# A change to a kernel

A Trainium2 kernel in raw Bass. Each change is traced through the code before it is run; then its result is given, and at the end why.

## The inputs

From the reference program:

~~~python
kernel_name = 'mk_seq_preln_d1_jaxref_r4_5ad24f'
_drawn_inputs = setup_inputs
def setup_inputs(seed: int=0):
    np.random.seed(seed)
    _w = jnp.asarray
    def _L0_attn_setup():
        import jax, jax.numpy as jnp
        import numpy as np
        EMB = 256
        HEADS = 16
        key = jax.random.key(seed)
        ks = jax.random.split(key, 6)
        s = 1.0 / np.sqrt(EMB)
        x = jax.random.normal(ks[0], (2, 512, EMB), dtype=jnp.float32)
        Wk = jax.random.normal(ks[1], (EMB, EMB), dtype=jnp.float32) * s
        Wq = jax.random.normal(ks[2], (EMB, EMB), dtype=jnp.float32) * s
        Wv = jax.random.normal(ks[3], (EMB, EMB), dtype=jnp.float32) * s
        Wo = jax.random.normal(ks[4], (EMB, EMB), dtype=jnp.float32) * s
        bo = jax.random.normal(ks[5], (EMB,), dtype=jnp.float32) * s
        return {'x': x, 'Wk': Wk, 'Wq': Wq, 'Wv': Wv, 'Wo': Wo, 'bo': bo}
    _L0_attn_in = _L0_attn_setup()
    def _L0_ffn_setup():
        import jax, jax.numpy as jnp
        import numpy as np
        B, T, D = (4, 512, 256)
        H, DH, E, SEL = (8, 64, 5, 2)
        def _topk_mask(logits, k):
            _, idx = jax.lax.top_k(logits, k)
            return jnp.sum(jax.nn.one_hot(idx, logits.shape[-1], dtype=logits.dtype), axis=-2)
        key = jax.random.key(seed)
        ks = jax.random.split(key, 7)
        s = 0.02
        x = jax.random.normal(ks[0], (B, T, D), dtype=jnp.float32)
        Wq = jax.random.normal(ks[1], (D, H * DH), dtype=jnp.float32) * s
        Wk = jax.random.normal(ks[2], (D, H * DH), dtype=jnp.float32) * s
        Ws = jax.random.normal(ks[3], (D, H * E), dtype=jnp.float32) * s
        Wd = jax.random.normal(ks[4], (D, H * E), dtype=jnp.float32) * s
        Wv = jax.random.normal(ks[5], (E, D, DH), dtype=jnp.float32) * s
        Wo = jax.random.normal(ks[6], (E, DH, D), dtype=jnp.float32) * s
        return {'x': x, 'Wq': Wq, 'Wk': Wk, 'Ws': Ws, 'Wd': Wd, 'Wv': Wv, 'Wo': Wo}
    _L0_ffn_in = _L0_ffn_setup()
    _d = {'L0_attn_x': _L0_attn_in['x'], 'L0_attn_Wk': _L0_attn_in['Wk'], 'L0_attn_Wq': _L0_attn_in['Wq'], 'L0_attn_Wv': _L0_attn_in['Wv'], 'L0_attn_Wo': _L0_attn_in['Wo'], 'L0_attn_bo': _L0_attn_in['bo'], 'L0_ffn_Wq': _L0_ffn_in['Wq'], 'L0_ffn_Wk': _L0_ffn_in['Wk'], 'L0_ffn_Ws': _L0_ffn_in['Ws'], 'L0_ffn_Wd': _L0_ffn_in['Wd'], 'L0_ffn_Wv': _L0_ffn_in['Wv'], 'L0_ffn_Wo': _L0_ffn_in['Wo']}
    _x0 = _d['L0_attn_x']
    _d['L0_attn_x'] = jax.random.normal(jax.random.fold_in(jax.random.key(seed), 1), (32, 512, 256), dtype=_x0.dtype)
    del _x0
    return _d
def setup_inputs(seed=0):
    import zlib
    import numpy as np
    out = dict(_drawn_inputs(seed))
    spreads = {}
    factors = {'L0_attn_Wk': 2.908,
     'L0_attn_Wq': 2.859,
     'L0_ffn_Wq': 8.0,
     'L0_ffn_Wk': 8.0,
     'L0_ffn_Ws': 6.204,
     'L0_ffn_Wd': 5.668,
     'L0_ffn_Wv': 2.857,
     'L0_ffn_Wo': 2.765}
    for name, (base, spread) in spreads.items():
        noise = np.random.default_rng([zlib.crc32(name.encode()), seed]).standard_normal(out[name].shape)
        drawn = base * np.exp(spread * noise) if base else spread * noise
        out[name] = jnp.asarray(drawn.astype(out[name].dtype))
    for name, factor in factors.items():
        out[name] = (out[name] * factor).astype(out[name].dtype)
    return out
~~~

## The kernel

This version passes the check below. Parts that the changes do not touch are left out, as marked.

~~~python
from contextlib import ExitStack
import numpy as np
import concourse.bass as bass
from concourse import mybir
NB, T, D = 32, 512, 256
F32, BF, F32R = mybir.dt.float32, mybir.dt.bfloat16, mybir.dt.float32r
ALU, ACT, AX = mybir.AluOpType, mybir.ActivationFunctionType, mybir.AxisListType
A_FROM, E_FROM, V_FROM = 0, 6, 7
F_FROM, X_FROM, U_FROM = 30, 35, 36
MIX, MIX_MORE = (33, 37, 40, 43), (34, 38, 42, 43)
PERIOD, FIRST, BEYOND = 16, -20, 64
SPLIT = 12
PLACE = {
    "front": [(28, 1), (29, 1), (32, 1), (33, 1), (34, 2), (37, 1), (40, 1), (40, 2)],
    "tx": [(-16, 2), (-15, 2)],
    "tn": [(26, 2), (26, 2)],
    "pj": [(-14, 1), (-13, 1), (-12, 1), (-11, 2)],
    "v": [(-12, 2), (-10, 2), (-7, 2), (-4, 2)],
    "wo": [(23, 0), (23, 1)],
    "gates": [(29, 2), (30, 1), (30, 2), (31, 1)],
    "fo": [(57, 1), (58, 1)],
    "tu": [(54, 1), (54, 1), (54, 2)],
    "sums": [(39, 1), (43, 1), (47, 0), (51, 0)],
    "tro": [(39 + 4 * p, 2) for p in range(4)],
    "trs": [(39 + 4 * p, 2) for p in range(4)],
    "mx": [(4 + 4 * j, 1) for j in range(4)],
    "fmx": [(34, 1), (37, 2), (41, 2), (45, 2)],
}
HOLD = {"mx": 0.5, "fmx": 0.5}
def banks():
    order = sorted((r % PERIOD, s, list(PLACE).index(name), i)
                   for name, places in PLACE.items() for i, (r, s) in enumerate(places))
    free, chosen = [0, 0], {}
    for turn in range(2):
        for r, s, kind, i in order:
            name = list(PLACE)[kind]
            now = 2 * (r + PERIOD * turn) + s
            if name == "fo":
                free = [max(free[0], free[1], now) + 1] * 2
                continue
            k = min((0, 1), key=lambda k: (max(free[k], now), free[k]))
            free[k] = max(free[k], now) + HOLD.get(name, 1)
            chosen[name, i] = k
    return chosen
BANK = banks()
THREE = ((0, 0), (1, 0), (0, 1))
class Waits:
    def __init__(self, e):
        self.e, self.seen = e, {}
    def wait_ge(self, sem, value):
        if value > self.seen.get(sem, 0):
            self.e.wait_ge(sem, value)
            self.seen[sem] = value
class Count(dict):
    def __missing__(self, key):
        return 0
    def up(self, key):
        self[key] += 1
        return self[key]
def program(nc, t):
    nb = t["nb"]
    ctx = ExitStack()
    with ctx:
        def sb(name, shape, dt=F32):
            return ctx.enter_context(nc.sbuf_tensor("s_" + name, shape, dt))
        def sem(name):
            return ctx.enter_context(nc.semaphore("m_" + name))
        def dram(name, shape, dt):
            return nc.dram_tensor("w_" + name, shape, dt, kind="Internal").ap()
# ... lines 70 to 75 left out
        wo = sb("wo", [128, 2, 256])
# ... lines 77 to 80 left out
        fo = sb("fo", [128, 5, 256])
# ... lines 82 to 100 left out
        ont = sb("ont", [128, 2, 512])
# ... lines 102 to 125 left out
        pmax = ctx.enter_context(nc.psum_tensor("pmax", [128, 1024], F32))
        pexp = ctx.enter_context(nc.psum_tensor("pexp", [128, 1024], F32))
        oa = ctx.enter_context(nc.psum_tensor("oa", [128, 512], F32))
        of = ctx.enter_context(nc.psum_tensor("of", [128, 512], F32))
        bank = [ctx.enter_context(nc.psum_tensor(f"bank{i}", [128, 512], F32)) for i in range(2)]
# ... lines 131 to 139 left out
        def at(q, r):
            d = q - r
            return d // PERIOD if d % PERIOD == 0 and 0 <= d < PERIOD * nb else None
        def within(q, first, n):
            for k in range(n):
                if (b := at(q, first + k)) is not None:
                    return b, k
            return None, 0
        def due(q, s, name, i):
            r, slot = PLACE[name][i]
            return at(q, r) if slot == s else None
        def spot(name, i):
            r, slot = PLACE[name][i]
            return r + slot // 2
# ... lines 154 to 159 left out
        def wait_values(w, pair):
            if pair < ours:
                w.wait_ge(m["fv"], 9 * (pair + 1))
            else:
                w.wait_ge(m["lv"], 9 * (pair - ours + 1))
        def wait_products(w, pair):
            if pair < ours:
                w.wait_ge(m["um"], 4 * (pair + 1))
            else:
                w.wait_ge(m["lu"], mixed[pair, 1] - 1)
        def two_parts(b, k4):
            return fh[:, 0, :, :] if b == 0 and k4 % 2 else pt[:, :, :]
        def rows(b):
            return xa[:, b % 3, :, :]
        triples = range(FIRST, PERIOD * (nb - 1) + BEYOND)
        late = PERIOD * (nb - 1) + V_FROM + 16
        def sync_program(e):
            w = Waits(e)
            def load(b):
                if b:
                    w.wait_ge(m["tpx"], 2 * b)
                if b >= 3:
                    w.wait_ge(m["tpn"], 2 * (b - 2))
                e.dma_start(xn[:, :, :], t["x"][b].rearrange("(c p) n -> p c n", p=128)).then_inc(m["x"], 16)
            def load_again(b):
                if b >= 3:
                    w.wait_ge(m["out"], 16 * (b - 2))
                e.dma_start(rows(b), t["x"][b].rearrange("(c p) n -> p c n", p=128)).then_inc(m[f"xr{b % 3}"], 16)
            def store(b):
                w.wait_ge(m["resf"], 4 * (b + 1))
                if b:
                    w.wait_ge(m["out"], 16 * b)
                e.dma_start(t["out"][b].rearrange("(c p) n -> p c n", p=128), rows(b)).then_inc(m["out"], 16)
            def parts_out(b, k4):
                k = 4 * b + k4
                c, z = divmod(k4, 2)
                w.wait_ge(m["lo"], k + 1)
                if k >= 2:
                    w.wait_ge(m[f"pw{z}"], 16 * (k // 2))
                if b >= 2:
                    w.wait_ge(m[f"pi{c}"], 128 * (b - 1))
                e.dma_start(parts[b % 2, c, z].rearrange("s p n -> p s n"),
                            two_parts(b, k4).bitcast(F32)).then_inc(m[f"pw{z}"], 16)
# ... lines 203 to 215 left out
            def maxima_out(b, j):
                k = 4 * b + j
                w.wait_ge(m["ml"], k + 1)
                if k:
                    w.wait_ge(m["mw"], 16 * k)
                if k >= 2:
                    w.wait_ge(m["mr"], 32 * (k - 1))
                e.dma_start(rows_a[k % 2], mrow[:, :].bitcast(F32)).then_inc(m["mw"], 16)
            def maxima_in(b, j):
                k = 4 * b + j
                w.wait_ge(m["mw"], 16 * (k + 1))
                if k:
                    w.wait_ge(m["mr"], 32 * k)
                if b:
                    w.wait_ge(m["ae"], 32 * (b - 1) + 8 * j + 8)
                src = rows_a[k % 2].rearrange("(g i c) n -> g i (c n)", g=2, i=2)
                for g in range(2):
                    e.dma_start(qs[64 * g + 48:64 * g + 49, 2 * j:2 * j + 2, :].bitcast(F32),
                                src[g:g + 1]).then_inc(m["mr"], 16)
            def expert_maxima_out(b, p):
                pair = 4 * b + p
                w.wait_ge(m["mfr"], pair + 1)
                if pair:
                    w.wait_ge(m["fw"], 16 * pair)
                if pair >= 2:
                    w.wait_ge(m["fr"], 32 * (pair - 1))
                e.dma_start(rows_f[pair % 2], frow[:, :].bitcast(F32)).then_inc(m["fw"], 16)
            def expert_maxima_in(b, p):
                pair = 4 * b + p
                w.wait_ge(m["fw"], 16 * (pair + 1))
                w.wait_ge(m["init"], 1)
                if pair:
                    w.wait_ge(m["fr"], 32 * pair)
                if pair >= 2:
                    w.wait_ge(m["fe"], 4 * (pair - 1))
                src = rows_f[pair % 2].rearrange("(u c) n -> u (c n)", u=2)
                for u in range(2):
                    e.dma_start(shift[64 * u:64 * u + 1, pair % 2, :].bitcast(F32), src[u:u + 1]).then_inc(m["fr"], 16)
            for q in triples:
# ... lines 255 to 275 left out
                for p in range(4):
                    if (b := at(q, spot("fmx", p))) is not None:
                        expert_maxima_out(b, p)
                if (b := at(q, -2)) is not None and b:
                    parts_in(b, 0, 0)
                    parts_in(b, 0, 1)
# ... lines 282 to 285 left out
                    if (b := at(q, spot("mx", j))) is not None:
                        maxima_in(b, j)
                for p in range(4):
                    if (b := at(q, spot("fmx", p))) is not None:
                        expert_maxima_in(b, p)
                for k4 in range(4):
                    if (b := at(q, spot("pj", k4))) is not None:
                        parts_out(b, k4)
                        if b == 0 and k4 == 1:
                            parts_in(0, 0, 0)
                            parts_in(0, 0, 1)
                if (b := at(q, 63)) is not None:
                    store(b)
                if (b := at(q, 16)) is not None:
                    load_again(b)
                if (b := at(q, -20)) is not None and b > 1:
                    load(b)
            for name in m:
                if name.startswith("w_"):
                    w.wait_ge(m[name], 32 if name == "w_fo" else 16)
            w.wait_ge(m["x"], 16 * nb)
            for i in range(3):
                if i < nb:
                    w.wait_ge(m[f"xr{i}"], 16 * len(range(i, nb, 3)))
            w.wait_ge(m["pw0"], 32 * nb)
            w.wait_ge(m["pw1"], 32 * nb)
            w.wait_ge(m["pi0"], 128 * nb)
            w.wait_ge(m["pi1"], 128 * nb)
            w.wait_ge(m["mw"], 16 * 4 * nb)
            w.wait_ge(m["mr"], 32 * 4 * nb)
            w.wait_ge(m["fw"], 16 * 4 * nb)
            w.wait_ge(m["fr"], 32 * 4 * nb)
            w.wait_ge(m["out"], 16 * nb)
        def tensor_program(e):
            w = Waits(e)
            free = {}
            def take(place, *gone):
                for name, value in free.get(place, ()):
                    w.wait_ge(m[name], value)
                free[place] = gone
                return bank[place] if place in (0, 1) else (pmax if place == "max" else pexp)
            def transpose_x(b, f):
                w.wait_ge(m["w_ident"], 16)
                w.wait_ge(m["na"], b + 1)
                bk = take(BANK["tx", f], ("xt", 2 * b + f + 1))
                for i in range(4):
                    r = e.transpose(bk[:, 128 * i:128 * i + 128], xn[:, i, 128 * f:128 * f + 128], ident[:, :])
                r.then_inc(m["tpx"], 1)
            def project(b, k4):
                c, z = divmod(k4, 2)
                w.wait_ge(m["w_wk" if z else "w_wq"], 16)
                w.wait_ge(m["xt"], 2 * (b + 1))
                bk = take(BANK["pj", k4], ("lo", 4 * b + k4 + 1))
                for f in range(2):
                    r = e.matmul(bk[:, :], (wq, wk)[z][:, f, 128 * c:128 * c + 128], xt[:, f, :],
                                 start=(f == 0), stop=(f == 1))
                r.then_inc(m["pj"], 1)
            def scores_max(b, i, qc):
                w.wait_ge(m[f"pi{i // 4}"], 128 * (b + 1))
                ps = take("max", ("mxa", 32 * b + 4 * i + qc + 1))
                for g in range(2):
                    r = e.matmul(ps[:, 512 * g:512 * g + 512], qs[64 * g:64 * g + 48, i, 128 * qc:128 * qc + 128],
                                 ks[64 * g:64 * g + 48, i, :], start=True, stop=True)
                r.then_inc(m["am"], 1)
            def transpose_max(b, j):
                w.wait_ge(m["mxa"], 32 * b + 8 * j + 8)
                bk = take(BANK["mx", j], ("ml", 4 * b + j + 1))
                e.transpose(bk[0:16, 0:128], mxa[:, (4 * b + j) % 2, :], ident[:, :]).then_inc(m["mt"], 1)
            def values(b, kc):
                w.wait_ge(m["w_wv"], 16)
                w.wait_ge(m["xt"], 2 * (b + 1))
                bk = take(BANK["v", kc], ("vev", 4 * b + kc + 1))
                for f in range(2):
                    r = e.matmul(bk[:, 0:256], xt[:, f, 128 * kc:128 * kc + 128], wv[:, f, :],
                                 start=(f == 0), stop=(f == 1))
                r.then_inc(m["av"], 1)
            def scores_exp(b, j, kc, y):
                i = 2 * j + y
                w.wait_ge(m["ginit"], 3)
                w.wait_ge(m["mr"], 32 * (4 * b + j + 1))
                ps = take("exp", ("exa", 32 * b + 8 * j + 2 * kc + y + 1))
                for g in range(2):
                    r = e.matmul(ps[:, 512 * g:512 * g + 512], ks[64 * g:64 * g + 49, i, 128 * kc:128 * kc + 128],
                                 qs[64 * g:64 * g + 49, i, :], start=True, stop=True)
                r.then_inc(m["ae"], 1)
            def attend(b, j, kc):
                step = 32 * b + 8 * j + 2 * kc
                w.wait_ge(m["exa"], step + 2)
                w.wait_ge(m["vev"], 4 * b + kc + 1)
                w.wait_ge(m["ginit"], 3)
                w.wait_ge(m["init"], 1)
                if kc == 0 and 4 * b + j:
                    w.wait_ge(m["ta"], 4 * b + j)
                for h in range(4):
                    r = e.matmul(oa[32 * h:32 * h + 17, :], v32[:, b % 2, kc, 4 * j + h, :],
                                 pa[:, (step + h // 2) % 3, 512 * (h % 2):512 * (h % 2) + 512],
                                 start=(kc == 0), stop=(kc == 3))
                r.then_inc(m["apv"], 1)
            def out_project(b, i2):
                w.wait_ge(m["w_wo"], 16)
                w.wait_ge(m["ont"], 2 * (b + 1))
                bk = take(BANK["wo", i2], ("resa", 2 * b + i2 + 1))
                for i in range(2):
                    for f in range(2):
                        tc = 2 * i2 + i
                        r = e.matmul(bk[:, 256 * i:256 * i + 256], ont[:, f, 128 * tc:128 * tc + 128], wo[:, f, :],
                                     start=(f == 0), stop=(f == 1))
                r.then_inc(m["wo"], 1)
            def transpose_n(b, f):
                w.wait_ge(m["nf"], b + 1)
                bk = take(BANK["tn", f], ("xfl", 2 * b + f + 1))
                for i in range(4):
                    r = e.transpose(bk[:, 128 * i:128 * i + 128], xn[:, i, 128 * f:128 * f + 128], ident[:, :])
                r.then_inc(m["tpn"], 1)
            def gates(b, i):
                w.wait_ge(m["wlo"], 3)
                w.wait_ge(m["xfl"], 2 * (b + 1))
                bk = take(BANK["gates", i], ("cmp", 4 * b + i + 1))
                for n, (x, y) in enumerate(THREE):
                    for f in range(2):
                        r = e.matmul(bk[:, 0:400], xf[:, x, f, 128 * i:128 * i + 128], fg[:, y, f, :],
                                     start=(n + f == 0), stop=(n + f == 3))
                r.then_inc(m["fg"], 1)
            def front(b, k8):
                p, z = divmod(k8, 2)
                w.wait_ge(m["wlo"], 3)
                w.wait_ge(m["xfl"], 2 * (b + 1))
                bk = take(BANK["front", k8], ("ff", 8 * b + k8 + 1))
                for n, (x, y) in enumerate(THREE):
                    for f in range(2):
                        r = e.matmul(bk[:, :], (fq, fk)[z][:, y, f, 128 * p:128 * p + 128], xf[:, x, f, :],
                                     start=(n + f == 0), stop=(n + f == 3))
                r.then_inc(m["fj"], 1)
            def expert_max(b, p, qc):
                pair, B = 4 * b + p, p % 2
                w.wait_ge(m["fhi"], 2 * pair + 2)
                ps = take("max", ("mxf", 4 * pair + qc + 1))
                for u in range(2):
                    r = e.matmul(ps[:, 512 * u:512 * u + 512], fh[64 * u:64 * u + 64, B, 0, 128 * qc:128 * qc + 128],
                                 fh[64 * u:64 * u + 64, B, 1, :], start=True, stop=True)
                r.then_inc(m["fm"], 1)
            def transpose_expert_max(b, p):
                pair = 4 * b + p
                w.wait_ge(m["mxf"], 4 * pair + 4)
                bk = take(BANK["fmx", p], ("mfr", pair + 1))
                e.transpose(bk[0:8, 0:128], mxf[:, pair % 2, :], ident[:, :]).then_inc(m["ft"], 1)
            def expert_exp(b, p, kc):
                pair = 4 * b + p
# ... lines 434 to 470 left out
            def transpose_outputs(b, p):
                pair = 4 * b + p
                w.wait_ge(m["osb"], pair + 1)
                bk = take(BANK["tro", p], ("ots", pair + 1))
                for i in range(4):
                    r = e.transpose(bk[:, 128 * i:128 * i + 128], osb[:, 128 * i:128 * i + 128], ident[:, :])
                r.then_inc(m["tro"], 1)
            def transpose_sums(b, p):
                pair = 4 * b + p
                w.wait_ge(m["ssb"], pair + 1)
                bk = take(BANK["trs", p], ("w2", pair + 1))
                for i in range(4):
                    r = e.transpose(bk[:, 128 * i:128 * i + 128], ssb[:, 128 * i:128 * i + 128], ident[:, :])
                r.then_inc(m["trs"], 1)
            def transpose_u(b, k3):
                if 4 * b + 3 >= ours:
# ... lines 487 to 496 left out
            def expert_out(b, g):
                w.wait_ge(m["w_fo"], 32)
                w.wait_ge(m["ut"], 3 * (b + 1))
                two = [take(i, ("resf", 4 * b + 2 * g + i + 1)) for i in range(2)]
                for x in range(5):
                    for i in range(2):
                        r = e.matmul(two[i][:, 0:256], ut[64 * i:64 * i + 64, 2 * x + g, :],
                                     fo[64 * i:64 * i + 64, x, :], start=(x == 0), stop=(x == 4))
                r.then_inc(m["fo"], 1)
            def keep_busy(times, n=256):
                w.wait_ge(m["w_wq"], 16)
                for _ in range(times):
                    e.matmul(of[:, 0:n], wq[:, 0, 0:128], wq[:, 1, 0:n], start=True, stop=True)
            def other(q, s):
                for j in range(4):
                    if (b := due(q, s, "mx", j)) is not None:
                        transpose_max(b, j)
                for k8 in range(8):
                    if (b := due(q, s, "front", k8)) is not None:
                        front(b, k8)
                for f in range(2):
                    if (b := due(q, s, "tx", f)) is not None:
                        transpose_x(b, f)
                for f in range(2):
                    if (b := due(q, s, "tn", f)) is not None:
                        transpose_n(b, f)
                for k4 in range(4):
                    if (b := due(q, s, "pj", k4)) is not None:
                        project(b, k4)
                for kc in range(4):
                    if (b := due(q, s, "v", kc)) is not None:
                        values(b, kc)
                for i2 in range(2):
                    if (b := due(q, s, "wo", i2)) is not None:
                        out_project(b, i2)
                for i in range(4):
                    if (b := due(q, s, "gates", i)) is not None:
                        gates(b, i)
                for g in range(2):
                    if (b := due(q, s, "fo", g)) is not None:
                        expert_out(b, g)
                for k3 in range(3):
                    if (b := due(q, s, "tu", k3)) is not None:
                        transpose_u(b, k3)
                for p in range(4):
                    if (b := due(q, s, "sums", p)) is not None:
                        expert_sums(b, p)
                for p in range(4):
                    if (b := due(q, s, "tro", p)) is not None:
                        transpose_outputs(b, p)
                for p in range(4):
                    if (b := due(q, s, "trs", p)) is not None:
                        transpose_sums(b, p)
                for p in range(4):
                    if (b := due(q, s, "fmx", p)) is not None:
                        transpose_expert_max(b, p)
# ... lines 553 to 596 left out
        def scalar_program(e):
            w = Waits(e)
            def copy_xt(b, f):
                w.wait_ge(m["tpx"], 2 * b + f + 1)
                if b:
                    w.wait_ge(m["av"], 4 * b)
                    w.wait_ge(m["pj"], 4 * b)
                e.copy(xt[:, f, :], bank[BANK["tx", f]][:, :]).then_inc(m["xt"], 1)
            def high_part(b, k4):
                k = 4 * b + k4
                w.wait_ge(m["pj"], k + 1)
                for before in (k - 2,) if b == 0 else (2, 3) if k == 4 else (k - 1,):
                    if before >= 0:
                        w.wait_ge(m[f"pw{before % 2}"], 16 * (before // 2 + 1))
                e.copy(two_parts(b, k4)[:, 0, :], bank[BANK["pj", k4]][:, :]).then_inc(m["hi"], 1)
            def copy_max(b, j):
                k = 4 * b + j
                w.wait_ge(m["mt"], k + 1)
                if k:
                    w.wait_ge(m["mw"], 16 * k)
                e.copy(mrow[:, :], bank[BANK["mx", j]][0:16, 0:128]).then_inc(m["ml"], 1)
            def copy_v(b, kc):
                w.wait_ge(m["av"], 4 * b + kc + 1)
                w.wait_ge(m["ginit"], 3)
                if b >= 2:
                    w.wait_ge(m["apv"], 16 * (b - 2) + 13 + kc)
                e.copy(v32[:, b % 2, kc, :, 0:16],
                       bank[BANK["v", kc]][:, 0:256].rearrange("p (h d) -> p h d", h=16)).then_inc(m["vev"], 1)
            def exponential(b, j, kc, y):
                step = 32 * b + 8 * j + 2 * kc + y
                w.wait_ge(m["ae"], step + 1)
                if step >= 3:
                    w.wait_ge(m["apv"], (step - 3) // 2 + 1)
                e.activation(pa[:, step % 3, :], pexp[:, :], ACT.Exp, scale=0.0625).then_inc(m["exa"], 1)
            def normal(x, out, k):
                for i in range(4):
                    r = e.activation(out[:, i, :], x[:, i, :], ACT.Identity, bias=nm[:, k, i:i + 1],
                                     scale=rs[:, k, i:i + 1])
                return r
            def copy_xf(b, f):
                w.wait_ge(m["tpn"], 2 * b + f + 1)
                if b:
                    w.wait_ge(m["fj"], 8 * b)
                    w.wait_ge(m["fg"], 4 * b)
                e.copy(xf[:, 0, f, :], bank[BANK["tn", f]][:, :]).then_inc(m["xf"], 1)
            def copy_gates(b, i):
                w.wait_ge(m["fg"], 4 * b + i + 1)
                if b:
                    wait_values(w, 4 * b - 1)
                    w.wait_ge(m["mask"], b)
                e.copy(xg[:, i, :], bank[BANK["gates", i]][:, 0:400]).then_inc(m["xg"], 1)
            def sigmoid_exp(b):
                w.wait_ge(m["xg"], 4 * b + 4)
                if b:
                    w.wait_ge(m["wvx"], b)
                e.activation(sg[:, :, :, :].rearrange("p i h e -> p i (h e)"), xg[:, :, 320:360], ACT.Exp,
                             scale=-1.0).then_inc(m["sgx"], 1)
            def expert_high(b, k8):
                p, z = divmod(k8, 2)
                pair = 4 * b + p
                w.wait_ge(m["fj"], 2 * pair + z + 1)
                if pair >= 2:
                    w.wait_ge(m["fm"], 4 * (pair - 1))
                e.copy(fh[:, p % 2, z, :], bank[BANK["front", k8]][:, :]).then_inc(m["fhi"], 1)
                if pair >= 3:
                    w.wait_ge(m["fe"], 4 * (pair - 2))
                e.copy(ff[:, pair % 3, z, :], bank[BANK["front", k8]][:, :]).then_inc(m["ff"], 1)
            def copy_expert_max(b, p):
                pair = 4 * b + p
                w.wait_ge(m["ft"], pair + 1)
                if pair:
                    w.wait_ge(m["fw"], 16 * pair)
                e.copy(frow[:, :], bank[BANK["fmx", p]][0:8, 0:128]).then_inc(m["mfr"], 1)
            def expert_exponential(b, p, kc):
                step = 4 * (4 * b + p) + kc
                w.wait_ge(m["fe"], step + 1)
                if step >= 3:
                    old = step - 3
                    w.wait_ge(m["fpv"], old + 1)
                    if old % 4 == 3:
                        w.wait_ge(m["sm"], old // 4 + 1)
                    else:
                        w.wait_ge(m["sum"], 4 * (old // 4) + (4 if old % 4 == 2 else 2))
                e.activation(pf[:, step % 3, :], pexp[:, :], ACT.Exp, scale=0.125).then_inc(m["exf"], 1)
            def copy_out(b, p):
                pair = 4 * b + p
                w.wait_ge(m["fpv"], 4 * pair + 4)
                if pair:
                    w.wait_ge(m["tro"], pair)
                e.copy(osb[:, :], of[:, :]).then_inc(m["osb"], 1)
            def copy_sums(b, p):
                pair = 4 * b + p
                w.wait_ge(m["sm"], pair + 1)
                if pair:
                    w.wait_ge(m["trs"], pair)
                e.copy(ssb[:, :], bank[BANK["sums", p]][:, :]).then_inc(m["ssb"], 1)
            def copy_tokens(b, p):
                pair = 4 * b + p
                w.wait_ge(m["tro"], pair + 1)
                if pair:
                    wait_products(w, pair - 1)
                e.copy(ots[:, :, :], bank[BANK["tro", p]][:, :].rearrange("p (i d) -> p i d", d=128)
                       ).then_inc(m["ots"], 1)
            def copy_u(b, k3):
                n = slice(4 * k3, min(4 * k3 + 4, 10))
                w.wait_ge(m["tu"], 3 * b + k3 + 1)
                if b:
                    w.wait_ge(m["fo"], 2 * b)
                e.copy(ut[:, n, :].rearrange("p n t -> p (n t)"), bank[BANK["tu", k3]][:, 0:128 * (n.stop - n.start)]
                       ).then_inc(m["ut"], 1)
            def other(q, s):
                for j in range(4):
                    if (b := due(q, s, "mx", j)) is not None:
                        copy_max(b, j)
                for k8 in range(8):
                    if (b := due(q, s, "front", k8)) is not None:
                        expert_high(b, k8)
                for f in range(2):
                    if (b := due(q, s, "tx", f)) is not None:
                        copy_xt(b, f)
                for f in range(2):
                    if (b := due(q, s, "tn", f)) is not None:
                        copy_xf(b, f)
                for k4 in range(4):
                    if (b := due(q, s, "pj", k4)) is not None:
                        high_part(b, k4)
                for kc in range(4):
                    if (b := due(q, s, "v", kc)) is not None:
                        copy_v(b, kc)
                for i in range(4):
                    if (b := due(q, s, "gates", i)) is not None:
                        copy_gates(b, i)
                        if i == 3:
                            sigmoid_exp(b)
                for k3 in range(3):
                    if (b := due(q, s, "tu", k3)) is not None:
                        copy_u(b, k3)
                for p in range(4):
                    if (b := due(q, s, "sums", p)) is not None:
                        copy_sums(b, p)
                for p in range(4):
                    if (b := due(q, s, "tro", p)) is not None:
                        copy_tokens(b, p)
                for p in range(4):
                    if (b := due(q, s, "fmx", p)) is not None:
                        copy_expert_max(b, p)
            def weights():
                for i, (name, to, n) in enumerate((("w_fq", fq, 512), ("w_fk", fk, 512), ("w_fg", fg, 400))):
                    w.wait_ge(m[name], 16)
                    e.copy(to[:, 0, :, :], ff[:, i, :, 0:n]).then_inc(m["whi"], 1)
# ... lines 747 to 773 left out
        def vector_program(e):
            w, n = Waits(e), Count()
            def step(instruction):
                instruction.then_inc(m["v"], 1)
                return n.up("v")
            def initial():
                e.memset(oa[:, :], 0.0)
                e.memset(ones[:, :], 1.0)
                e.memset(shift[:, :, :].bitcast(F32), 0.0)
                for i in range(5):
                    e.memset(base[:, :, i:i + 1], float(i))
                k = step(e.memset(sel[:, :].bitcast(F32), 0.0))
                w.wait_ge(m["v"], k)
                e.memset(sel[0:1, :].bitcast(F32), 1.0)
                e.memset(sel[64:65, :].bitcast(F32), 1.0).then_inc(m["init"], 1)
            def statistics(x, k, some):
                made = [step(e.bn_stats(st[:, k, i, :], x[:, i, :])) for i in some]
                for i, value in zip(some, made):
                    w.wait_ge(m["v"], value)
                    n["mv", k] = step(e.bn_aggr(mv[:, k, i, :], st[:, k, i, :]))
            def variance(k):
                w.wait_ge(m["v"], n["mv", k])
                return e.tensor_scalar_add(ve[:, k, :], mv[:, k, :, 1], 1e-5)
            def shift_rows(k):
                return e.scalar_tensor_tensor(nm[:, k, :], mv[:, k, :, 0], -1.0, rs[:, k, :], ALU.mult, ALU.mult)
            def low_part(b, k4):
                k = 4 * b + k4
                w.wait_ge(m["hi"], k + 1)
                pt = two_parts(b, k4)
                e.tensor_tensor(pt[:, 1, :], bank[BANK["pj", k4]][:, :], pt[:, 0, :].bitcast(F32),
                                ALU.subtract).then_inc(m["lo"], 1)
            def row_max(b, i, qc):
                k = 4 * b + i // 2
                w.wait_ge(m["am"], 32 * b + 4 * i + qc + 1)
                if k >= 2:
                    w.wait_ge(m["mt"], k - 1)
                to = mxa[:, k % 2, :].rearrange("p (g n) -> p g n", g=2)
                place = 4 * (i % 2) + qc
                e.tensor_reduce(to[:, :, place:place + 1], pmax[:, :].rearrange("p (g n) -> p g n", g=2), AX.X, ALU.max,
                                negate=True).then_inc(m["mxa"], 1)
            def gather(b, j):
                w.wait_ge(m["apv"], 16 * b + 4 * j + 4)
                if 4 * b + j:
                    w.wait_ge(m["comb"], 4 * b + j)
                e.transpose(t1[:, :], oa[:, :]).then_inc(m["ta"], 1)
            def combine(b, j):
                a = j % 2
                w.wait_ge(m["ta"], 4 * b + j + 1)
                t4 = t1[:, :].rearrange("p (k j) -> p k j", j=32)
                k = step(e.reciprocal(rca[:, :], t4[:, :, 16]))
                w.wait_ge(m["v"], k)
                if a == 0 and 4 * b + j:
                    w.wait_ge(m["ont"], 2 * b + j // 2)
                e.tensor_tensor(comb[:, :].rearrange("p (k j) -> p k j", j=32)[:, :, 16 * a:16 * a + 16], t4[:, :, 0:16],
                                rca[:, :].unsqueeze(2).to_broadcast([128, 16, 16]), ALU.mult).then_inc(m["comb"], 1)
            def turn(b, j):
                w.wait_ge(m["comb"], 4 * b + j + 1)
                if b:
                    w.wait_ge(m["wo"], 2 * b)
                e.transpose(ont[:, j // 2, :], comb[:, :]).then_inc(m["ont"], 1)
            def residual_first(b, i2):
                x = rows(b)
                w.wait_ge(m["wo"], 2 * b + i2 + 1)
                w.wait_ge(m["xb"], 4 * (b + 1))
                e.tensor_tensor(x[:, 2 * i2:2 * i2 + 2, :],
                                bank[BANK["wo", i2]][:, :].rearrange("p (i n) -> p i n", i=2),
                                x[:, 2 * i2:2 * i2 + 2, :], ALU.add).then_inc(m["resa"], 1)
            def compare(b, i):
                gl, to = (x.rearrange("p (g e) -> p g e", e=5)
                          for x in (bank[BANK["gates", i]][:, 320:400], xg[:, i, 320:400]))
                w.wait_ge(m["xg"], 4 * b + i + 1)
                if b:
                    w.wait_ge(m["ranked"], 9 * b)
                for d in range(1, 5):
                    r = e.tensor_tensor(cmp[:, d - 1, 16 * i:16 * i + 16, 0:5 - d], gl[:, :, d:5], to[:, :, 0:5 - d],
                                        ALU.is_gt)
                r.then_inc(m["cmp"], 1)
            def masks(b):
                w.wait_ge(m["ranked"], 9 * b + 9)
                if b >= 2:
                    w.wait_ge(m["w2"], 4 * (b - 1))
                e.tensor_scalar(mask[:, b % 2, :, :, :, :].rearrange("p i z h e -> p (i z h e)"),
                                rank[:, :, :].rearrange("p g e -> p (g e)"), 1.5, None,
                                ALU.is_lt).then_inc(m["mask"], 1)
            def sigmoid(b):
                w.wait_ge(m["sgx"], b + 1)
                k = step(e.tensor_scalar_add(sg[:, :, :, :], sg[:, :, :, :], 1.0))
                w.wait_ge(m["v"], k)
                e.reciprocal(sg[:, :, :, :], sg[:, :, :, :]).then_inc(m["sgr"], 1)
            def weights():
                for i, (to, n) in enumerate(((fq, 512), (fk, 512), (fg, 400))):
                    w.wait_ge(m["whi"], i + 1)
                    e.tensor_tensor(to[:, 1, :, :], ff[:, i, :, 0:n], to[:, 0, :, :].bitcast(F32),
                                    ALU.subtract).then_inc(m["wlo"], 1)
            def low_xf(b, f):
                w.wait_ge(m["xf"], 2 * b + f + 1)
                e.tensor_tensor(xf[:, 1, f, :], bank[BANK["tn", f]][:, :], xf[:, 0, f, :].bitcast(F32),
                                ALU.subtract).then_inc(m["xfl"], 1)
            def expert_row_max(b, p, qc):
                pair = 4 * b + p
                w.wait_ge(m["fm"], 4 * pair + qc + 1)
                if pair >= 2:
                    w.wait_ge(m["ft"], pair - 1)
                to = mxf[:, pair % 2, :].rearrange("p (u n) -> p u n", u=2)
                e.tensor_reduce(to[:, :, qc:qc + 1], pmax[:, :].rearrange("p (u n) -> p u n", u=2), AX.X, ALU.max,
                                negate=True).then_inc(m["mxf"], 1)
            def expert_weights(b, p):
                pair = 4 * b + p
                bk = bank[BANK["trs", p]][:, :].rearrange("p (i a u z) -> p i u a z", i=4, a=2, u=2)
                w.wait_ge(m["trs"], pair + 1)
                k = step(e.tensor_reduce(rcf[:, :, :], bk[:, :, :, :, 0], AX.X, ALU.add))
                w.wait_ge(m["v"], k)
# ... lines 886 to 892 left out
            def mix_values(b, p, some):
# ... lines 894 to 904 left out
                for x in some:
# ... lines 906 to 917 left out
                    if x:
                        w.wait_ge(m["lv"], done + 2 * x)
                        e.tensor_tensor(to, to, prod, ALU.add).then_inc(m["lv"], 1)
                        n.up("lv")
            def mix_outputs(b, p, u):
                pair, h = 4 * b + p, 2 * p + u
                w.wait_ge(m["ots"], pair + 1)
                w.wait_ge(m["w2"], pair + 1)
                w.wait_ge(m["lv"], n["lv"])
                if b and h == 0:
                    w.wait_ge(m["tu"], 3 * b)
                if pair == ours and p:
                    w.wait_ge(m["um"], 4 * pair)
                    w.wait_ge(m["ua"], 14 * b + 4 * p - 2)
                to = pa[:, 1:3, :].rearrange("p x n -> p (x n)")[:, 0:1280].rearrange("p (e i k) -> p e i k", e=5, i=4)
                to = to if h else uu[:, :, :, :]
                if n["lu"]:
                    w.wait_ge(m["lu"], n["lu"])
                e.tensor_tensor(
                    to.rearrange("p e i k -> p i e k"),
                    ots[:, :, 64 * u:64 * u + 64].unsqueeze(2).to_broadcast([128, 4, 5, 64]),
                    w2[:, :, u, :].unsqueeze(3).to_broadcast([128, 4, 5, 64]), ALU.mult).then_inc(m["lu"], 1)
                n.up("lu")
                if h:
                    w.wait_ge(m["lu"], n["lu"])
                    e.tensor_tensor(uu[:, :, :, :], uu[:, :, :, :], to, ALU.add).then_inc(m["lu"], 1)
                    n.up("lu")
            def residual_second(b, g):
                x = rows(b)
                w.wait_ge(m["fo"], 2 * b + g + 1)
                for i in range(2):
                    e.tensor_tensor(x[:, 2 * g + i, :], bank[i][:, 0:256], x[:, 2 * g + i, :],
                                    ALU.add).then_inc(m["resf"], 1)
            def other(q, s):
                for f in range(2):
                    if (b := due(q, s, "tn", f)) is not None:
                        low_xf(b, f)
                for k4 in range(4):
                    if (b := due(q, s, "pj", k4)) is not None:
                        low_part(b, k4)
                for p in range(4):
                    if (b := due(q, s, "trs", p)) is not None:
                        expert_weights(b, p)
                for i in range(4):
                    if (b := due(q, s, "gates", i)) is not None:
                        compare(b, i)
            def residuals(q, s):
                for i2 in range(2):
                    if (b := due(q, s, "wo", i2)) is not None:
                        residual_first(b, i2)
                for g in range(2):
                    if (b := due(q, s, "fo", g)) is not None:
                        residual_second(b, g)
            initial()
            for q in triples:
                if q == SPLIT:
                    weights()
                b, k = within(q, A_FROM, 16)
                if b is not None:
                    row_max(b, k // 2, 2 * (k % 2))
                x, kx = within(q, F_FROM, 16)
                if q >= late and x is not None:
                    expert_row_max(x, kx // 4, kx % 4)
                other(q - 1, 2)
                if (b := at(q, V_FROM + 16)) is not None:
                    turn(b, 3)
                if (b := at(q, 24)) is not None:
                    w.wait_ge(m["resa"], 2 * b + 2)
                    if b:
                        w.wait_ge(m["nmf"], b)
                    statistics(rows(b), 1, (0, 1))
                b, k = within(q, A_FROM, 16)
                if b is not None:
                    row_max(b, k // 2, 2 * (k % 2) + 1)
                residuals(q, 0)
                residuals(q, 1)
                other(q, 0)
                for j in range(3):
                    if (b := at(q, V_FROM + 4 + 4 * j)) is not None:
                        combine(b, j)
                        if j == 1:
                            turn(b, j)
                if q < late and x is not None:
                    expert_row_max(x, kx // 4, kx % 4)
                other(q, 1)
                for j in range(4):
                    if (b := at(q, V_FROM + 3 + 4 * j)) is not None:
                        gather(b, j)
                        if j == 3:
                            combine(b, j)
# ... lines 1008 to 1014 left out
                    if b:
                        w.wait_ge(m["nf"], b)
                    shift_rows(1).then_inc(m["nmf"], 1)
                if (b := at(q, 32)) is not None:
                    sigmoid(b)
                if (b := at(q, 33)) is not None:
                    masks(b)
                for p in range(4):
                    if (b := at(q, MIX[p])) is not None and 4 * b + p >= ours:
                        mix_values(b, p, (0, 1))
                    if (b := at(q, MIX_MORE[p])) is not None and 4 * b + p >= ours:
                        mix_values(b, p, (2, 3, 4))
                    for u in range(2):
                        if (b := at(q, 40 + 4 * p + u)) is not None and 4 * b + p >= ours:
                            mix_outputs(b, p, u)
                if (b := at(q, -18)) is not None:
                    w.wait_ge(m["x"], 16 * (b + 1))
                    if b:
                        w.wait_ge(m["nma"], b)
                    statistics(xn, 0, (0, 1, 2, 3))
                    if b:
                        w.wait_ge(m["rsa"], b)
                    variance(0).then_inc(m["vea"], 1)
                if (b := at(q, -17)) is not None:
                    w.wait_ge(m["rsa"], b + 1)
                    if b:
                        w.wait_ge(m["na"], b)
                    shift_rows(0).then_inc(m["nma"], 1)
        def gpsimd_program(e):
            w, n = Waits(e), Count()
            def add_bias(b):
                x = rows(b)
                w.wait_ge(m["w_bo"], 16)
                w.wait_ge(m[f"xr{b % 3}"], 16 * (b // 3 + 1))
                for i in range(4):
                    e.tensor_tensor(x[:, i, :], x[:, i, :], bo[:, :], ALU.add).then_inc(m["xb"], 1)
            def ranks(b):
                w.wait_ge(m["init"], 1)
# ... lines 1053 to 1056 left out
                for d in range(1, 5):
                    w.wait_ge(m["ranked"], 9 * b + 2 * d - 1)
                    e.tensor_tensor(rank[:, :, 0:5 - d], rank[:, :, 0:5 - d], cmp[:, d - 1, :, 0:5 - d],
                                    ALU.add).then_inc(m["ranked"], 1)
                    w.wait_ge(m["ranked"], 9 * b + 2 * d)
                    e.tensor_tensor(rank[:, :, d:5], rank[:, :, d:5], cmp[:, d - 1, :, 0:5 - d],
                                    ALU.subtract).then_inc(m["ranked"], 1)
            def weights_in(b):
                w.wait_ge(m["mask"], b + 1)
                w.wait_ge(m["sgr"], b + 1)
                if b:
                    wait_values(w, 4 * b - 1)
                e.tensor_tensor(wvx[:, :, :, :], sg[:, :, :, :], mask[:, b % 2, :, 0, :, :],
                                ALU.mult).then_inc(m["wvx"], 1)
            def mix_values(b, p, some):
# ... lines 1072 to 1078 left out
                for x in some:
# ... lines 1080 to 1090 left out
                    if x:
                        w.wait_ge(m["fv"], 9 * pair + 2 * x)
                        e.tensor_tensor(to, to, prod, ALU.add).then_inc(m["fv"], 1)
                        n["fv"] = 9 * pair + 2 * x + 1
            def add_sums(b, p, kc):
# ... lines 1096 to 1098 left out
                for u in range(2):
# ... lines 1100 to 1104 left out
                    else:
                        was = acc[:, u, :]
                        w.wait_ge(m["sum"], 4 * pair + u + 1)
                    e.tensor_tensor(acc[:, u, :], was, pf[:, (first + kc) % 3, cut], ALU.add).then_inc(m["sum"], 1)
            def mix_outputs(b, p, u):
                pair = 4 * b + p
                h = 2 * p + u
                w.wait_ge(m["ots"], pair + 1)
                w.wait_ge(m["w2"], pair + 1)
                if h == 0 and b:
                    w.wait_ge(m["tu"], 3 * b)
                if n["fv"]:
                    w.wait_ge(m["fv"], n["fv"])
                for i2 in range(2):
                    cut = slice(2 * i2, 2 * i2 + 2)
                    if n["ua"]:
                        w.wait_ge(m["ua"], n["ua"])
                    to = pu[:, :].rearrange("p (e i k) -> p e i k", e=5, i=2) if h else uu[:, :, cut, :]
                    e.tensor_tensor(
                        to.rearrange("p e i k -> p i e k"),
                        ots[:, cut, 64 * u:64 * u + 64].unsqueeze(2).to_broadcast([128, 2, 5, 64]),
                        w2[:, cut, u, :].unsqueeze(3).to_broadcast([128, 2, 5, 64]), ALU.mult).then_inc(m["um"], 1)
                    if h:
                        w.wait_ge(m["um"], 4 * pair + 2 * u + i2 + 1)
                        e.tensor_tensor(uu[:, :, cut, :], uu[:, :, cut, :], to, ALU.add).then_inc(m["ua"], 1)
                        n.up("ua")
            e.memset(nhalf[:, :], -0.5)
# ... lines 1132 to 1174 left out
def kernel(L0_attn_x, L0_attn_Wk, L0_attn_Wq, L0_attn_Wv, L0_attn_Wo, L0_attn_bo, L0_ffn_Wq, L0_ffn_Wk, L0_ffn_Ws,
# ... lines 1176 to 1178 left out
    def qk(w):
        return np.asarray(w).T.reshape(256, 2, 8, 16).transpose(0, 1, 3, 2).reshape(256, 256)
# ... lines 1181 to 1197 left out
    t = {k: nc.dram_tensor("in_" + k, v.shape, mybir.dt.from_np(v.dtype), kind="ExternalInput").ap()
         for k, v in arrays.items()}
    t["out"] = nc.dram_tensor("out_y", (nb, T, D), mybir.dt.float32, kind="ExternalOutput").ap()
# ... lines 1201 to 1205 left out
~~~

## The check

Each version is built for the chip and then run in the instruction-level simulator with its race detector on. The run must end, and the outputs must be finite and agree with the reference within bounds. A version can fail by a data race, a semaphore race, a deadlock, NaN or inf, wrong values, a read of memory that it has not written, or a refusal by the build. The simulator fills memory that was never written with NaN and refuses most reads of bytes that still belong to an earlier tile.

## Change 1, to the kernel above

~~~diff
--- before.py
+++ after.py
@@ -16,13 +16,13 @@
     "tn": [(26, 2), (26, 2)],
     "pj": [(-14, 1), (-13, 1), (-12, 1), (-11, 2)],
     "v": [(-12, 2), (-10, 2), (-7, 2), (-4, 2)],
-    "wo": [(23, 0), (23, 1)],
+    "wo": [(23, 0), (23, 2)],
     "gates": [(29, 2), (30, 1), (30, 2), (31, 1)],
     "fo": [(57, 1), (58, 1)],
     "tu": [(54, 1), (54, 1), (54, 2)],
     "sums": [(39, 1), (43, 1), (47, 0), (51, 0)],
-    "tro": [(39 + 4 * p, 2) for p in range(4)],
-    "trs": [(39 + 4 * p, 2) for p in range(4)],
+    "tro": [(40, 0), (43, 2), (47, 2), (51, 2)],
+    "trs": [(40, 0), (43, 2), (47, 2), (51, 2)],
     "mx": [(4 + 4 * j, 1) for j in range(4)],
     "fmx": [(34, 1), (37, 2), (41, 2), (45, 2)],
 }
@@ -35,7 +35,7 @@
         for r, s, kind, i in order:
             name = list(PLACE)[kind]
             now = 2 * (r + PERIOD * turn) + s
-            if name == "fo":
+            if name in ("fo", "wo"):
                 free = [max(free[0], free[1], now) + 1] * 2
                 continue
             k = min((0, 1), key=lambda k: (max(free[k], now), free[k]))
@@ -381,15 +381,16 @@
                                  pa[:, (step + h // 2) % 3, 512 * (h % 2):512 * (h % 2) + 512],
                                  start=(kc == 0), stop=(kc == 3))
                 r.then_inc(m["apv"], 1)
-            def out_project(b, i2):
+            def out_project(b, g):
                 w.wait_ge(m["w_wo"], 16)
                 w.wait_ge(m["ont"], 2 * (b + 1))
-                bk = take(BANK["wo", i2], ("resa", 2 * b + i2 + 1))
-                for i in range(2):
-                    for f in range(2):
-                        tc = 2 * i2 + i
-                        r = e.matmul(bk[:, 256 * i:256 * i + 256], ont[:, f, 128 * tc:128 * tc + 128], wo[:, f, :],
-                                     start=(f == 0), stop=(f == 1))
+                two = [take(i, ("resa", 4 * b + 2 * g + i + 1)) for i in range(2)]
+                for f in range(2):
+                    for turn in range(2):
+                        for i in range(2):
+                            tc, half = 2 * g + i, 64 * (i ^ turn)
+                            r = e.matmul(two[i][:, 0:256], ont[half:half + 64, f, 128 * tc:128 * tc + 128],
+                                         wo[half:half + 64, f, :], start=(f + turn == 0), stop=(f + turn == 2))
                 r.then_inc(m["wo"], 1)
             def transpose_n(b, f):
                 w.wait_ge(m["nf"], b + 1)
@@ -526,9 +527,9 @@
                 for kc in range(4):
                     if (b := due(q, s, "v", kc)) is not None:
                         values(b, kc)
-                for i2 in range(2):
-                    if (b := due(q, s, "wo", i2)) is not None:
-                        out_project(b, i2)
+                for g in range(2):
+                    if (b := due(q, s, "wo", g)) is not None:
+                        out_project(b, g)
                 for i in range(4):
                     if (b := due(q, s, "gates", i)) is not None:
                         gates(b, i)
@@ -831,13 +832,13 @@
                 if b:
                     w.wait_ge(m["wo"], 2 * b)
                 e.transpose(ont[:, j // 2, :], comb[:, :]).then_inc(m["ont"], 1)
-            def residual_first(b, i2):
+            def residual_first(b, g):
                 x = rows(b)
-                w.wait_ge(m["wo"], 2 * b + i2 + 1)
+                w.wait_ge(m["wo"], 2 * b + g + 1)
                 w.wait_ge(m["xb"], 4 * (b + 1))
-                e.tensor_tensor(x[:, 2 * i2:2 * i2 + 2, :],
-                                bank[BANK["wo", i2]][:, :].rearrange("p (i n) -> p i n", i=2),
-                                x[:, 2 * i2:2 * i2 + 2, :], ALU.add).then_inc(m["resa"], 1)
+                for i in range(2):
+                    e.tensor_tensor(x[:, 2 * g + i, :], bank[i][:, 0:256], x[:, 2 * g + i, :],
+                                    ALU.add).then_inc(m["resa"], 1)
             def compare(b, i):
                 gl, to = (x.rearrange("p (g e) -> p g e", e=5)
                           for x in (bank[BANK["gates", i]][:, 320:400], xg[:, i, 320:400]))
@@ -962,9 +963,9 @@
                     if (b := due(q, s, "gates", i)) is not None:
                         compare(b, i)
             def residuals(q, s):
-                for i2 in range(2):
-                    if (b := due(q, s, "wo", i2)) is not None:
-                        residual_first(b, i2)
+                for g in range(2):
+                    if (b := due(q, s, "wo", g)) is not None:
+                        residual_first(b, g)
                 for g in range(2):
                     if (b := due(q, s, "fo", g)) is not None:
                         residual_second(b, g)
@@ -978,18 +979,19 @@
                 x, kx = within(q, F_FROM, 16)
                 if q >= late and x is not None:
                     expert_row_max(x, kx // 4, kx % 4)
+                residuals(q - 1, 2)
                 other(q - 1, 2)
                 if (b := at(q, V_FROM + 16)) is not None:
                     turn(b, 3)
                 if (b := at(q, 24)) is not None:
-                    w.wait_ge(m["resa"], 2 * b + 2)
+                    w.wait_ge(m["resa"], 4 * b + 4)
                     if b:
                         w.wait_ge(m["nmf"], b)
                     statistics(rows(b), 1, (0, 1))
+                residuals(q, 0)
                 b, k = within(q, A_FROM, 16)
                 if b is not None:
                     row_max(b, k // 2, 2 * (k % 2) + 1)
-                residuals(q, 0)
                 residuals(q, 1)
                 other(q, 0)
                 for j in range(3):
~~~

### Trace

1. The hunks, in the diff's order.
 - `PLACE`: `wo[1]` goes from (23, 1) to (23, 2). `tro[0]` and `trs[0]` go from (39, 2) to (40, 0); the other three stay at 43, 47 and 51, slot 2.
 - `banks()`: "wo" joins "fo", so both banks advance together and `BANK["wo", i]` no longer exists.
 - `out_project`: takes banks 0 and 1, runs eight K=64 matmuls, and frees on `resa` at 4 per batch.
 - Tensor `other`: rename only.
 - `residual_first`: two [128, 256] adds from `bank[0]` and `bank[1]`, each incrementing `resa`.
 - `residuals`: rename only.
 - Vector loop: new `residuals(q - 1, 2)`, `resa` wait `4 * b + 4`, and `residuals(q, 0)` moved before the second `row_max`.

2. Are any users of the missing `BANK["wo", ...]` keys left? The printed users were in `out_project` and `residual_first`, and both now index `bank[i]` or `take(i, ...)`. `due` and `spot` read `PLACE`, which keeps "wo". No printed line raises a KeyError.

3. Do the `resa` counts agree? For b=0, g=0 the increments give 1 (bank 0) and 2 (bank 1); g=1 gives 3 and 4. The takes register `4 * b + 2 * g + i + 1`, which is 1, 2, 3, 4. At b=15 they run 61 to 64, and at b=31 125 to 128. The statistics wait is 4, 64, 128. `m["wo"]` still rises twice per batch, so `turn`'s `2 * b` and the residual's `2 * b + g + 1` hold. One engine increments `resa`, in FIFO order, and each value marks one add.

4. Are the arithmetic and accumulation right? For i=0 the halves are 0 (turn 0) and 64 (turn 1); for i=1 they are 64 and 0. Over f=0, 1 each bank therefore sums all four 64-row pieces, which is the old 256-term contraction. `start` is true only at f=0, turn=0, the first write to each bank. `stop` is true only at f=1, turn=1. The output is 256 columns at column 0, with tc = 2g+i. The residual adds it to `x[:, 2 * g + i, :]`, the matching token chunk. The Trainium skill's PSUM page says `first_mm` clears the bank's bits; only one group lives in each bank here.

5. Are the new operands legal? `ont[64:128, f, ...]` and `wo[64:128, f, :]` both start at partition 64, so the row position agrees, and both are F32. An output of 256 fp32 is 1 KiB, inside one bank. Each vector add has one PSUM input and one SBUF input.

6. Can two row tiles write one bank at the same time? The Trainium skill's PSUM page warns that different row tiles may not access one bank together.
 - The sequence is M1 (rows 0, bank 0), M2 (rows 64, bank 1), M3 (rows 64, bank 0), M4 (rows 0, bank 1), then M5 (rows 0, bank 0), M6 (rows 64, bank 1), M7 (rows 64, bank 0), M8 (rows 0, bank 1).
 - M3 against M1: M3 uses the row tile of M2, so it follows M2. M2 starts no earlier than M1 and has the same size. The TensorE page says matmuls start and end in program order, so M1 has finished when M2 has.
 - M4 against M2: M4 starts no earlier than M3, which follows M2.
 - M5 against M3: M5 follows M4 on rows 0, and M4 ends after M3. M6 against M4: M6 starts no earlier than M5, which follows M4.
 - The second f repeats this. In bank 0 the alternation `i ^ turn` always puts a matmul of the later row tile between two writes; in bank 1 the matmul between them is of the earlier row tile. Pipeline drain at the boundary is the thinnest margin, but no printed line makes the two overlap.

7. Can `out_project(b, 0)` at (23, 0) deadlock by taking both banks? The users just before it are at phase 6: `tu` twice in slot 1, then `v` and `tu[2]` in slot 2. Their consumers are the scalar `copy_v` and `copy_u`; those of slot 2 are neighbours in scalar `other(22, 2)`. The old `wo[0]` already waited for one bank here, and the new one also waits for the other. `copy_u` waits for `tu` and an older `fo`, neither of which needs this projection. Closed.

8. Does moving `residuals(23, 0)` ahead of the second `row_max` create a cycle? It waits for `wo`, whose matmuls wait for `ont` from `turn(b, 3)`, issued just before on the vector queue.
 - The tensor order of scores against `other` is in omitted lines (553 to 596), but both possible orders can be tested. If the second `scores_max` comes first, it waits only for `mxa` of the first `row_max`, already issued. If it comes later, the vector queue no longer stands on it.
 - A cycle would need an `expert_max` between the second `scores_max` and slot 0. No printed line puts one there.
 - The old order had a bank reused in slot 1 of q=23 (`wo[1]` or `sums[0]`) after a residual placed after the second `row_max`. For that to end, the second scores must precede slot 1 on the tensor queue.

9. Can `sums[0]` at (39, 1) and `wo[1]` at (23, 2) proceed? In steady state both are phase 7. `expert_sums` (omitted in part) takes a bank and would wait for `resa` 4b+1 or 4b+2, now issued before the second `row_max`. Then `wo[1]` needs that sum's consumer, `copy_sums`, which waits for `sm` and `trs` of the previous pair. For p=0 that is p=3 of the batch before, at 51 − 16 = 35, earlier than 39. It goes on.

10. `tro[0]`/`trs[0]` at (40, 0), phase 8, need `resa` 4b+3 and 4b+4. The vector issues those in `residuals(q - 1, 2)` at q=24, after the first `row_max` of q=24. Could the tensor wait before issuing that first `scores_max`? The unchanged dependence of slot 0 at q=23 on `turn(b, 3)`, which also stands after the first `row_max` (or after the late `expert_row_max`), already needs those scores to be issued ahead of slot 0. The same loop order serves q=24, so the wait can be met.

11. Slot 1 of phase 8 (`mx[1]`, `front[6]`) waits for `ots` or `w2`. Vector `other(q, 0)` produces `w2` after the second `row_max`; step 8 showed that the second scores precede slot 1. `copy_tokens` waits for the products of the previous pair, one batch earlier. Vector `mix_outputs(b, 0, 0)` at q=40 stands after `other(40, 0)`, so its `w2` wait has its producer ahead. The gpsimd side waits by value.

12. Is `x` read safely? At q=24 `residuals(23, 2)` runs before the statistics, whose wait `4 * b + 4` covers all four adds. `xb` at `4 * (b + 1)` covers the bias writes, as before. The `ont` overwrite by `turn` still waits for `wo` at `2 * b`, incremented by the last matmul of each group; matmuls end in order, so earlier ones have finished reading.

13. The last batch: for b=31, slot 2 of q=519 is consumed at q=520, inside `triples`, which ends before 16·31+64 = 560. For `q >= late` = 519 the `expert_row_max` comes first, the arrangement that `turn` already depended on.

14. Weighing: no certain fault was found. The riskiest new access is the pair of row tiles accumulating into one bank, closed by the order of `half = 64 * (i ^ turn)` with in-order matmuls. Next is the wait of (40, 0) on `resa`, closed by `residuals(q - 1, 2)` together with the old `turn` dependence. The omitted tensor loop leaves a small risk of deadlock. The forecast is that it passes.

Verdict before the run: it passes the check (chance of passing: 77 in 100).

### Result

The version failed with a data race.

~~~text
PsumBankConflict: PSUM bank conflict (core 0): PE WRITE(bank0) and the earlier PE WRITE(bank0) both use PSUM bank 6, partitions 0-31, and nothing orders them: the earlier instruction is PE instruction #359 and engine PE is only synchronized with PE instructions through #352. PSUM collision: two Tensor Engine matmuls from different row tiles (stationary operands at SBUF partitions 0 and 64, tiling mode 64x128) write the same PSUM bank quadrant (partitions 0-127 and 0-127) without ordering. The PE array runs different row tiles of one tiling mode concurrently; on trn2 this is NRT error 1004 (PSUM_COLLISION) at 4 or more fp32 columns per matmul and silently wrong sums at 1-2 columns.
Prior Instruction I-3475 :  PE Matmult wait:S[m_lo]>=12 out=[dt.float32@bank0_set:[[512, 128], [1, 256]]] in=[dt.float32@s_wo_set:[[512, 64], [1, 256]], dt.float32@s_ont_set:[[1024, 64], [1, 128]]] start_tensor_calc=True stop_tensor_calc=False tile_size=(64, 128) tile_position=(0, 0) 
Current Instruction I-3477 :  PE Matmult out=[dt.float32@bank0_set:[[512, 128], [1, 256]]] in=[dt.float32@s_wo_set+32768:[[512, 64], [1, 256]], dt.float32@s_ont_set+65536:[[1024, 64], [1, 128]]] start_tensor_calc=False stop_tensor_calc=False tile_size=(64, 128) tile_position=(64, 0) 
~~~

## Trying a fix

The message names two TensorE writes to `bank0`: I-3475 at tile position (0, 0) and I-3477 at (64, 0). The wait `m_lo>=12` is `take` for b=0, g=0. In the added loop these are i=0, f=0 with `turn` 0, then `turn` 1; `half = 64 * (i ^ turn)` gives rows 0, then 64. The matmul between them goes to bank 1, and PE is synchronized only through #352, not #359. Step 6 took in-order start and end as separation, but different row tiles run concurrently, so queue order is not enough. A repair must order the two tiles or keep each bank to one tile. The latter keeps the row tiling: bank 0 collects rows 0-63 of both token chunks, bank 1 rows 64-127, and the vector engine adds both partial sums. `expert_out` already has one tile per bank.

~~~diff
--- before.py
+++ after.py
@@ -386,10 +386,11 @@
                 w.wait_ge(m["ont"], 2 * (b + 1))
                 two = [take(i, ("resa", 4 * b + 2 * g + i + 1)) for i in range(2)]
-                for f in range(2):
-                    for turn in range(2):
+                for c in range(2):
+                    tc = 2 * g + c
+                    for f in range(2):
                         for i in range(2):
-                            tc, half = 2 * g + i, 64 * (i ^ turn)
-                            r = e.matmul(two[i][:, 0:256], ont[half:half + 64, f, 128 * tc:128 * tc + 128],
-                                         wo[half:half + 64, f, :], start=(f + turn == 0), stop=(f + turn == 2))
+                            r = e.matmul(two[i][:, 256 * c:256 * c + 256],
+                                         ont[64 * i:64 * i + 64, f, 128 * tc:128 * tc + 128],
+                                         wo[64 * i:64 * i + 64, f, :], start=(f == 0), stop=(f == 1))
                 r.then_inc(m["wo"], 1)
             def transpose_n(b, f):
@@ -838,6 +839,9 @@
                 w.wait_ge(m["xb"], 4 * (b + 1))
                 for i in range(2):
-                    e.tensor_tensor(x[:, 2 * g + i, :], bank[i][:, 0:256], x[:, 2 * g + i, :],
-                                    ALU.add).then_inc(m["resa"], 1)
+                    if i:
+                        w.wait_ge(m["resa"], 4 * b + 2 * g + 1)
+                    e.tensor_tensor(x[:, 2 * g:2 * g + 2, :],
+                                    bank[i][:, :].rearrange("p (i n) -> p i n", i=2),
+                                    x[:, 2 * g:2 * g + 2, :], ALU.add).then_inc(m["resa"], 1)
             def compare(b, i):
                 gl, to = (x.rearrange("p (g e) -> p g e", e=5)
~~~

Each bank now sees one row tile between two takes, so the reported pair is gone. Both 256-column groups fill one 2 KiB bank; the second `start` comes after the first group is complete. The second add reads `x` written by the first, and its wait for `4 * b + 2 * g + 1` orders them. `resa` still rises four times per batch, matching the takes. Rounding moves slightly. The main risk is a deadlock from the changed places, which the first fault could hide. Chance of passing: 85 in 100.

The patched version passed the check.

The run confirms that one row tile per bank removes the reported conflict; the added vector wait and the moved slots were not tested alone, and the patched version was not run on a chip. It cures the fault and keeps the row tiling, both banks and the new places. It gives up finished sums in PSUM: each vector add covers 512 columns instead of 256, and the second waits for the first.

## Why change 1 failed

The Trainium skill's PSUM page leaves synchronization between different row tiles on one bank to software. Before the change the full 128-row operands `ont[:, f, ...]` and `wo[:, f, :]` left no second row tile. That page measured error 1004 for such a pair at 4 or more columns, so a chip may be harmed too; this alternating order was not run there. The page also says that matmuls start and complete in program order, but that does not keep two row tiles from running at the same time, and it leaves the order between them to software.

The trace in hindsight. Step 6 cited the warning, then let same-size matmuls and "the thinnest margin" of drain stand for synchronization. The failing version has one `r.then_inc(m["wo"], 1)` after all eight matmuls and no wait inside the loops. Comparing `expert_out`, where bank and half share the index `i`, would have shown what was missing. Step 14 named this pair as the riskiest access but repeated the same closing.

Step 7 also named the preceding users only as the phase 6 ones. The wait `m_lo>=12` shows that one of the two banks was last held by `project(2, 3)` of phase 5, since 4·2+3+1=12; `banks()` puts it in bank 1, which `out_project` also takes before its first matmul. That does not alter the verdict.

To carry over. When matmuls of different row tiles of one tiling mode write the same quadrants of one PSUM bank, whether they accumulate or not, check that a semaphore wait that covers the earlier tile's matmul, or an explicit drain, lies between the two tiles' writes, or give each tile its own bank. Alternating banks and program order did not count as that ordering here.
